# A change to a kernel

A Trainium2 kernel in raw Bass. Each change is traced through the code before it is run; then its result is given, and at the end why.

## The inputs

From the reference program:

~~~python
kernel_name = 'mk_seq_preln_d1_jaxref_r8_3541b8'
~~~

The reference program's inputs, by name, type and shape:

~~~text
L0_attn_x: float32 [16, 256, 128]
L0_attn_Wk: float32 [128, 128]
L0_attn_Wv: float32 [128, 128]
L0_attn_Wq: float32 [128, 128]
L0_attn_Wout: float32 [128, 128]
L0_attn_W0: float32 [128, 128]
L0_attn_W1: float32 [128, 128]
L0_attn_Wg_decay: float32 [1, 128]
L0_attn_bg_decay: float32 [1]
L0_attn_Wg_lr: float32 [1, 128]
L0_attn_bg_lr: float32 [1]
L0_attn_Wg_mom: float32 [1, 128]
L0_attn_bg_mom: float32 [1]
L0_ffn_Wr: float32 [128, 8]
L0_ffn_W1: float32 [8, 128, 512]
L0_ffn_W2: float32 [8, 512, 128]
~~~

## The kernel

This version passes the check below. Parts that the changes do not touch are left out, as marked.

~~~python
from contextlib import ExitStack
import numpy as np
import concourse.bass as bass
from concourse import mybir
ALU = mybir.AluOpType
ACT = mybir.ActivationFunctionType
F32 = mybir.dt.float32
BF16 = mybir.dt.bfloat16
I32 = mybir.dt.int32
U32 = mybir.dt.uint32
AX = mybir.AxisListType.X
P = 128
EPS = 1e-5
ERR_CLIP = 5.0
GRAD_CLIP = 1.0
SCALE = 2.0 / 512.0
CAP_FACTOR = 1.25
GROUP = 4
WK, WKT, WVT, WQ, W0T, W1N, W1T, WOT = range(8)
def build(nc: bass.Bass, x: bass.AP, wpack: bass.AP, wsmall: bass.AP, biases: bass.AP,
          w_up: bass.AP, w_down: bass.AP, out: bass.AP):
    T, D = x.shape
    E, _, F = w_up.shape
    assert D == P
    TILES = T // P
    NB = TILES // GROUP
    COLS = GROUP * P
    CAP = int(CAP_FACTOR * T / E)
    ST = CAP // P
    HALF = CAP // 2
    FC = F // P
    assert NB == 8 and E == 8 and CAP == ST * P and HALF <= 512 and FC == 4
    C_MEAN, C_VAR, C_D, C_ID = D, D + 1, D + 2, D + 2 + E
    ROW = C_ID + 1
    NO_SLOT = float(2 ** 20)
    NO_TOKEN = float(T)
    disp = nc.dram_tensor("disp", [E * CAP, ROW], F32, kind="Internal").ap()
    with ExitStack() as ctx:
        def sb(name, shape, dt=F32):
            return ctx.enter_context(nc.sbuf_tensor(name, shape, dt))
        def sem(name):
            return ctx.enter_context(nc.semaphore(name))
        bank = [ctx.enter_context(nc.psum_tensor(f"bank{i}", [P, 512], F32)) for i in range(8)]
        ident = sb("ident", [P, P])
        centre = sb("centre", [P, P])
# ... lines 46 to 58 left out
        xr = sb("xr", [P, TILES * P])
# ... lines 60 to 70 left out
        ds = sb("ds", [P, 2, COLS])
# ... lines 72 to 89 left out
        rows = sb("rows", [P, TILES, ROW])
# ... lines 91 to 102 left out
        rs2 = sb("rs2", [P, TILES])
        rs2p = sb("rs2p", [P, TILES])
        nmr2 = sb("nmr2", [P, TILES])
        empty = sb("empty", [P, ST, ROW])
        dr = sb("dr", [P, E, ST, ROW])
        ids = sb("ids", [P, 2, ST], I32)
        ve3 = sb("ve3", [P, ST])
        rs3 = sb("rs3", [P, 2, ST])
        tn = sb("tn", [P, CAP])
        tt = sb("tt", [P, CAP])
        dd = sb("dd", [P, ST, E])
        th = sb("th", [P, ST, E])
        den = sb("den", [P, ST, E])
        rat = sb("rat", [P, ST, E])
        esum = sb("esum", [P, ST])
        pm = sb("pm", [P, ST])
        w1r = sb("w1r", [P, 2, F])
        w2r = sb("w2r", [P, 2, FC, P])
        ht = sb("ht", [P, FC, CAP])
        orow = sb("orow", [P, 2, ST, P])
        warm = sb("warm", [P, 2])
        spare = sb("spare", [P, 5])
        def w(k):
            return wts[:, k * P:(k + 1) * P]
        def tile(t, g):
            return t[:, g * P:(g + 1) * P]
        names = """wts_loaded small_loaded ident_ready consts_ready zeros_ready dve_consts empty_ready disp_init
            mv_stat mv_ready veps_ready rstd_ready xn_ready xt_done xnt_ready copied pre_done sig_ready a1_ready
            at_done a1t_ready err_done clip_ready et_done ert_ready dw_done ds1_ready ds_ready d1_ready g1_done
            gt_done setup_mm setup_ready gates_mm gate_step gates_ready upd_step gt_ready g0_mm w0_ready w1_ready
            mz_mm mz_ready n2_ready z_done silu_ready o_done x1_ready x1t_done x1t_ready lg_done
            mx_ready d_ready cand_ready best_ready hot_ready count_ready pos_mm own_ready pos_ready slot_ready
            over_ready idx_ready stat2_done mv2_ready scattered ve2_ready rs2_ready nm_ready base_ready base_ready_v
            rows_ids ve3_ready rs3_ready tn_ready tt_mm tt_ready h_mm h_ready y_mm
            dd_ready th_ready den_ready rat_ready esum_ready pm_ready fin_ready warmed""".split()
        S = {n: sem(n) for n in names}
        x_loaded = [sem(f"x_loaded{i}") for i in range(2)]
        base_stored = [sem(f"base_stored{i}") for i in range(2)]
        dr_loaded = [sem(f"dr_loaded{i}") for i in range(2)]
        w1_loaded = [sem(f"w1_loaded{i}") for i in range(2)]
        w2_loaded = [sem(f"w2_loaded{i}") for i in range(2)]
        sent = [sem(f"sent{i}") for i in range(2)]
        def wait(eng, s, count):
            if isinstance(count, int) and count <= 0:
                return
            eng.wait_ge(S[s] if isinstance(s, str) else s, count)
        block = ctx.enter_context(nc.Block())
        @block.sync
        def _(sp):
            def load_x(i, c):
                if isinstance(i, int) and c < 2:
                    pass
                else:
                    sp.wait_ge(x_loaded[c % 2], 16 * (i + c // 2))
                b = 2 * i + c
                sp.dma_start(xr[:, bass.ds(COLS * b, COLS)].rearrange("p (g d) -> p g d", d=P),
                             x_view[:, bass.ds(GROUP * b, GROUP), :]).then_inc(x_loaded[c % 2], 16)
            x_view = x.rearrange("(n p) d -> p n d", p=P)
            out_view = out.rearrange("(n p) d -> p n d", p=P)
            load_x(0, 0)
            sp.dma_start(wts[:], wpack).then_inc(S["wts_loaded"], 16)
            load_x(0, 1)
            sp.dma_start(gw[:], wsmall).then_inc(S["small_loaded"], 16)
            sp.dma_start(gate_b[:], biases.to_broadcast([P, 3])).then_inc(S["small_loaded"], 16)
            with sp.Fori(0, NB // 2 - 1) as i:
                load_x(i, 2)
                load_x(i, 3)
            sp.wait_ge(S["empty_ready"], 2)
            with sp.Fori(0, E) as e:
                sp.dma_start(disp[bass.ds(CAP * e, CAP), :].rearrange("(p s) c -> p s c", s=ST),
                             empty[:]).then_inc(S["disp_init"], 16)
            def load_weights(i, c):
                e = 2 * i + c
                wait(sp, "h_mm", 2 * FC * (e - 1))
                sp.dma_start(w1r[:, c % 2, :], w_up[bass.ds(e, 1)].rearrange("e d f -> d (e f)")
                             ).then_inc(w1_loaded[c % 2], 16)
                wait(sp, "y_mm", e - 1)
                sp.dma_start(w2r[:, c % 2], w_down[bass.ds(e, 1)].rearrange("e (c p) d -> p (e c) d", p=P)
                             ).then_inc(w2_loaded[c % 2], 16)
            def load_rows(i, c):
                if not (isinstance(i, int) and c < 2):
                    sp.wait_ge(dr_loaded[c % 2], 16 * (i + c // 2))
                e = 2 * i + c
                sp.dma_start(dr[:, bass.ds(e, 1)].rearrange("p e s c -> p (e s c)"),
                             disp[bass.ds(CAP * e, CAP), :].rearrange("(p s) c -> p (s c)", s=ST)
                             ).then_inc(dr_loaded[c % 2], 16)
            load_weights(0, 0)
            load_weights(0, 1)
            sp.wait_ge(S["scattered"], 16 * TILES)
            load_rows(0, 0)
            load_rows(0, 1)
            with sp.Fori(0, E // 2 - 1) as i:
                load_rows(i, 2)
                load_rows(i, 3)
            def store_base(k0, n, made, count):
                sp.wait_ge(S[made], count)
                sp.dma_start(out_view[:, k0:k0 + n, :],
                             xr[:, k0 * P:(k0 + n) * P].rearrange("p (g d) -> p g d", d=P)
                             ).then_inc(base_stored[made == "base_ready"], 16)
            BT = TILES // 4
            store_base(0, BT, "base_ready", 1)
            store_base(2 * BT, 2 * BT, "base_ready_v", 1)
            store_base(BT, BT, "base_ready", 2)
            load_weights(0, 2)
            load_weights(0, 3)
            with sp.Fori(1, E // 2 - 1) as i:
                load_weights(i, 2)
                load_weights(i, 3)
            sp.wait_ge(base_stored[0], 16)
            sp.wait_ge(base_stored[1], 32)
            sp.wait_ge(sent[0], 16 * ST * E // 2)
            sp.wait_ge(sent[1], 16 * ST * E // 2)
        @block.gpsimd
        def _(pool):
            g = nc.gpsimd
            def carry(k):
                g.tensor_tensor(spare[:, k:k + 1], eps[:, 0:1], eps[:, 0:1], ALU.add)
            g.memset(ident[:], 0.0).then_inc(S["ident_ready"], 1)
# ... lines 221 to 245 left out
            def keep_xnt(i, c):
                b = 2 * i + c
                pool.wait_ge(S["xnt_ready"], b + 1)
                g.tensor_copy(xnt_all[:, bass.ds(COLS * b, COLS)], xnt[:]).then_inc(S["copied"], 1)
# ... lines 250 to 284 left out
            def base_scales(h):
                n = TILES // 2
                k = slice(n * h, n * (h + 1))
                wait(pool, "rs2_ready", h)
                g.tensor_tensor(veps[:], rows[:, k, C_VAR], eps[:], ALU.add).then_inc(S["ve2_ready"], 1)
                pool.wait_ge(S["ve2_ready"], h + 1)
                g.tensor_tensor(rs2[:, k], veps[:], neg_half[:], ALU.pow).then_inc(S["rs2_ready"], 1)
            def rstd_rows(i, c):
                e = 2 * i + c
                pool.wait_ge(dr_loaded[c % 2], 16 * (i + c // 2 + 1))
                wait(pool, "rs3_ready", e)
                g.tensor_tensor(ve3[:], dr[:, bass.ds(e, 1), :, C_VAR].rearrange("p e s -> p (e s)"), eps[:, 0:ST], ALU.add).then_inc(S["ve3_ready"], 1)
                pool.wait_ge(S["ve3_ready"], e + 1)
                wait(pool, "dd_ready", e - 1)
                wait(pool, "tn_ready", e - 1)
                g.tensor_tensor(rs3[:, c % 2, :], ve3[:], neg_half[:, 0:ST], ALU.pow).then_inc(S["rs3_ready"], 1)
            def send(i, c):
                e = 2 * i + c
                pool.wait_ge(S["fin_ready"], e + 1)
                carry(c % 2 if c < 2 else 3 + c % 2)
                for s in range(ST):
                    g.indirect_dma_start(
                        out, bass.IndirectOffsetOnAxis(ap=ids[:, c % 2, s:s + 1].bitcast(U32), axis=0),
                        orow[:, c % 2, s, :], None, bounds_check=T - 1, oob_is_err=False
                    ).then_inc(sent[c % 2], 16)
            base_scales(0)
            rstd_rows(0, 0)
            base_scales(1)
            rstd_rows(0, 1)
            rstd_rows(0, 2)
            pool.wait_ge(base_stored[0], 16)
            pool.wait_ge(base_stored[1], 32)
            send(0, 0)
            rstd_rows(0, 3)
            send(0, 1)
            with pool.Fori(1, E // 2 - 1) as i:
                for c in (0, 1):
                    rstd_rows(i, c + 2)
                    send(i, c)
            send(0, E - 2)
            send(0, E - 1)
        @block.scalar
        def _(act):
            a = nc.scalar
            def turn_xn(i, c):
                b = 2 * i + c
                act.wait_ge(S["xt_done"], b + 1)
                wait(act, "err_done", b)
                wait(act, "copied", b)
                a.activation(xnt[:], bank[0][:], ACT.Copy, accum_out=xsum[:, bass.ds(b, 1)]
                             ).then_inc(S["xnt_ready"], 1)
            def sigmoid(i, c):
                b = 2 * i + c
                act.wait_ge(S["pre_done"], b + 1)
                wait(act, "ds_ready", b - 1)
                a.activation(sg[:, c % 2], bank[1][:], ACT.Sigmoid).then_inc(S["sig_ready"], 1)
            def turn_a1(i, c):
                b = 2 * i + c
                act.wait_ge(S["at_done"], b + 1)
                wait(act, "err_done", b)
                a.activation(a1t[:], bank[2][:], ACT.Copy).then_inc(S["a1t_ready"], 1)
            def turn_err(i, c):
                b = 2 * i + c
                act.wait_ge(S["et_done"], b + 1)
                wait(act, "dw_done", b)
                a.activation(ert[:], bank[4][:], ACT.Copy).then_inc(S["ert_ready"], 1)
# ... lines 351 to 369 left out
            def silu(i, c):
                b = 2 * i + c
                act.wait_ge(S["z_done"], b + 1)
                wait(act, "o_done", b)
                a.activation(st[:], bank[0][:], ACT.Silu).then_inc(S["silu_ready"], 1)
            def turn_x1(i, c):
                b = 2 * i + c
                act.wait_ge(S["x1t_done"], b + 1)
                wait(act, "lg_done", b)
                a.activation(x1t[:], bank[2][:], ACT.Copy).then_inc(S["x1t_ready"], 1)
            def base_rows(h):
                act.wait_ge(S["nm_ready"], 3)
                for k in range(TILES // 4 * h, TILES // 4 * (h + 1)):
                    ins = a.activation(tile(xr, k), rows[:, k, 0:D], ACT.Identity, bias=nmr2[:, k:k + 1],
                                       scale=rs2p[:, k:k + 1])
                ins.then_inc(S["base_ready"], 1)
            silu(0, 0)
            silu(0, 1)
# ... lines 388 to 390 left out
                    silu(i, c + 2)
            turn_x1(0, NB - 2)
            turn_x1(0, NB - 1)
            def turn_t(i, c):
                e = 2 * i + c
                act.wait_ge(S["tt_mm"], e + 1)
                wait(act, "h_mm", 2 * FC * e)
                a.activation(tt[:, 0:4 * P], bank[6][:], ACT.Copy)
                a.activation(tt[:, 4 * P:], bank[7][:, 0:P], ACT.Copy).then_inc(S["tt_ready"], 1)
            def relu(i, c):
                e = 2 * i + c
                for k in range(2 * FC):
                    half, f = divmod(k, FC)
                    act.wait_ge(S["h_mm"], 2 * FC * e + k + 1)
                    if k == 0:
                        wait(act, "y_mm", e)
                    a.activation(ht[:, f, half * HALF:(half + 1) * HALF], bank[k % 4][:, 0:HALF], ACT.Relu
                                 ).then_inc(S["h_ready"], 1)
            def tanh(i, c):
                e = 2 * i + c
                act.wait_ge(S["dd_ready"], e + 1)
                wait(act, "rat_ready", e)
                a.activation(th[:], dd[:], ACT.Tanh, scale=0.5).then_inc(S["th_ready"], 1)
            base_rows(0)
            turn_t(0, 0)
            tanh(0, 0)
            relu(0, 0)
            base_rows(1)
            turn_t(0, 1)
            tanh(0, 1)
            relu(0, 1)
# ... lines 422 to 433 left out
        def _(dve):
            v = nc.vector
            def carry():
                v.memset(spare[:, 2:3], 0.0)
# ... lines 438 to 459 left out
            def make_a1(i, c):
                b = 2 * i + c
                dve.wait_ge(S["sig_ready"], b + 1)
                wait(dve, "g1_done", b - 1)
                wait(dve, "ds_ready", b - 1)
                v.tensor_tensor(a1[:, c % 2], bank[1][:], sg[:, c % 2], ALU.mult).then_inc(S["a1_ready"], 1)
            def make_d1(i, c):
                b = 2 * i + c
                dve.wait_ge(S["dw_done"], b + 1)
                dve.wait_ge(S["ds_ready"], b + 1)
                wait(dve, "gt_done", b)
                v.tensor_tensor(d1[:], bank[5][:], ds[:, c % 2], ALU.mult).then_inc(S["d1_ready"], 1)
            def clip_err(i, c):
                b = 2 * i + c
                dve.wait_ge(S["err_done"], b + 1)
                wait(dve, "g1_done", b)
                v.tensor_scalar(er[:], bank[3][:], ERR_CLIP, -ERR_CLIP, ALU.min, ALU.max
                                ).then_inc(S["clip_ready"], 1)
# ... lines 478 to 525 left out
            LIMIT = GRAD_CLIP / SCALE
# ... lines 527 to 546 left out
            def router(i, c):
                b = 2 * i + c
                lg = bank[3][:, 0:GROUP * E].rearrange("p (g e) -> p g e", e=E)
                ps = bank[4][:, 0:GROUP * E].rearrange("p (g e) -> p g e", e=E)
                d = rows[:, bass.ds(GROUP * b, GROUP), C_D:C_D + E]
                def wide(t):
                    return t[:].rearrange("p (g o) -> p g o", o=1).to_broadcast([P, GROUP, E])
                def s0():
                    dve.wait_ge(S["lg_done"], b + 1)
                    v.reduce_max(mx[:], lg, AX).then_inc(S["mx_ready"], 1)
                def s1():
                    dve.wait_ge(S["mx_ready"], b + 1)
                    v.tensor_tensor(d, lg, wide(mx), ALU.subtract).then_inc(S["d_ready"], 1)
                def s2():
                    dve.wait_ge(S["d_ready"], b + 1)
                    v.scalar_tensor_tensor(
                        out=cand[:], in0=d, scalar=0.0,
                        in1=rank[:].rearrange("p (o e) -> p o e", o=1).to_broadcast([P, GROUP, E]),
                        op0=ALU.is_ge, op1=ALU.mult).then_inc(S["cand_ready"], 1)
                def s3():
                    dve.wait_ge(S["cand_ready"], b + 1)
                    v.reduce_max(best[:], cand[:], AX).then_inc(S["best_ready"], 1)
                def s4():
                    dve.wait_ge(S["best_ready"], b + 1)
                    v.tensor_tensor(hot[:, c % 2, 1:, :], cand[:], wide(best), ALU.is_equal
                                    ).then_inc(S["hot_ready"], 1)
                def s5():
                    dve.wait_ge(S["hot_ready"], b + 1)
                    with nc.allow_low_precision("counts up to 32 are exact in bfloat16"):
                        v.reduce_sum(hot[:, 1 - c % 2, 0, :], hot[:, c % 2].rearrange("p g e -> p e g"), AX
                                     ).then_inc(S["count_ready"], 1)
                def s6():
                    dve.wait_ge(S["pos_mm"], b + 1)
                    v.tensor_tensor(own[:], ps, hot[:, c % 2, 1:, :], ALU.mult).then_inc(S["own_ready"], 1)
                def s7():
                    dve.wait_ge(S["own_ready"], b + 1)
                    v.reduce_sum(pos[:], own[:], AX).then_inc(S["pos_ready"], 1)
                def s8():
                    dve.wait_ge(S["pos_ready"], b + 1)
                    v.scalar_tensor_tensor(out=slot[:], in0=best[:], scalar=-float(CAP), in1=pos[:],
                                           op0=ALU.mult, op1=ALU.add).then_inc(S["slot_ready"], 1)
                    v.tensor_scalar(over[:], pos[:], float(CAP), NO_SLOT, ALU.is_ge, ALU.mult
                                    ).then_inc(S["over_ready"], 1)
                def s9():
                    dve.wait_ge(S["over_ready"], b + 1)
                    v.scalar_tensor_tensor(out=idx[:, bass.ds(GROUP * b, GROUP)], in0=slot[:],
                                           scalar=float(E * CAP), in1=over[:], op0=ALU.add, op1=ALU.add
                                           ).then_inc(S["idx_ready"], 1)
                return [s0, s1, s2, s3, s4, s5, s6, s7, s8, s9]
# ... lines 596 to 598 left out
                    def step():
                        if k == 0:
                            dve.wait_ge(S["x1_ready"], b + 1)
                            wait(dve, "mv2_ready", 2 * b)
                            carry()
                        ins = v.bn_stats(stat2[:, k, :], rows[:, bass.ds(GROUP * b + k, 1), 0:D
                                                              ].rearrange("p a d -> p (a d)"))
                        if k == GROUP - 1:
                            ins.then_inc(S["stat2_done"], 1)
                    return step
                def aggr(k):
                    def step():
                        if k == 0:
                            dve.wait_ge(S["stat2_done"], b + 1)
                            carry()
                        ins = v.bn_aggr(mv2[:, k, :], stat2[:, k, :])
                        if k == GROUP - 1:
                            ins.then_inc(S["mv2_ready"], 1)
                    return step
                def put():
                    dve.wait_ge(S["mv2_ready"], 2 * b + 1)
                    v.tensor_copy(rows[:, bass.ds(GROUP * b, GROUP), C_MEAN:C_VAR + 1], mv2[:]
                                  ).then_inc(S["mv2_ready"], 1)
                return [one(k) for k in range(GROUP)], [aggr(k) for k in range(GROUP)] + [put]
            def second(i, c, last=False):
                r = router(i, c - 1)
                s, g = stats2(i, c)
                for step in (r[0], s[0], r[1], s[1], r[2], s[2], r[3], s[3], r[4], g[0], r[5], g[1], r[6], g[2],
                             r[7], g[3], r[8], g[4], r[9]):
                    step()
                if not last:
                    add_x(i, c + 1)
# ... lines 631 to 639 left out
            second(0, NB - 1, last=True)
            for step in router(0, NB - 1):
                step()
            def base_rows():
                for h in range(2):
                    k = slice(TILES // 2 * h, TILES // 2 * (h + 1))
                    dve.wait_ge(S["rs2_ready"], h + 1)
                    v.tensor_scalar(rs2p[:, k], rs2[:, k], 1.0, None, ALU.add).then_inc(S["nm_ready"], 1)
                    v.scalar_tensor_tensor(out=nmr2[:, k], in0=rs2[:, k], scalar=-1.0, in1=rows[:, k, C_MEAN],
                                           op0=ALU.mult, op1=ALU.mult).then_inc(S["nm_ready"], 2)
                    if h == 0:
                        norm_rows(0, 0)
                        scaled(0, 0)
                dve.wait_ge(S["nm_ready"], 6)
                for k in range(TILES // 2, TILES):
                    ins = v.tensor_scalar(tile(xr, k), rows[:, k, 0:D], rs2p[:, k:k + 1], nmr2[:, k:k + 1],
                                          ALU.mult, ALU.add)
                ins.then_inc(S["base_ready_v"], 1)
            def of(e, part):
                return dr[:, bass.ds(e, 1), :, part].rearrange("p e s c -> p (e s) c")
            def norm_rows(i, c):
                e = 2 * i + c
                dve.wait_ge(S["rs3_ready"], e + 1)
                wait(dve, "tt_mm", e)
                row = of(e, slice(0, ROW))
                for s in range(ST):
                    ins = v.tensor_scalar(tn[:, s * P:(s + 1) * P], row[:, s, 0:D], row[:, s, C_MEAN:C_MEAN + 1],
                                          rs3[:, c % 2, s:s + 1], ALU.subtract, ALU.mult)
                ins.then_inc(S["tn_ready"], 1)
            def scaled(i, c):
                e = 2 * i + c
                wait(dve, "th_ready", e)
                v.tensor_tensor(dd[:], of(e, slice(C_D, C_D + E)),
                                rs3[:, c % 2].rearrange("p (s o) -> p s o", o=1).to_broadcast([P, ST, E]),
                                ALU.mult).then_inc(S["dd_ready"], 1)
            def pmax(i, c):
                e = 2 * i + c
                dve.wait_ge(S["th_ready"], e + 1)
                v.tensor_scalar(den[:], th[:], -1.0, 1.0, ALU.mult, ALU.add).then_inc(S["den_ready"], 1)
                dve.wait_ge(S["den_ready"], e + 1)
                v.reciprocal(rat[:], den[:]).then_inc(S["rat_ready"], 1)
                dve.wait_ge(S["rat_ready"], e + 1)
                v.scalar_tensor_tensor(out=den[:], in0=th[:], scalar=1.0, in1=rat[:], op0=ALU.add,
                                       op1=ALU.mult).then_inc(S["esum_ready"], 1)
                dve.wait_ge(S["esum_ready"], 2 * e + 1)
                v.reduce_sum(esum[:], den[:], AX).then_inc(S["esum_ready"], 1)
                dve.wait_ge(S["esum_ready"], 2 * e + 2)
                v.reciprocal(pm[:], esum[:]).then_inc(S["pm_ready"], 1)
            def finish(i, c, first):
                e = 2 * i + c
                if not first:
                    dve.wait_ge(sent[c % 2], 16 * ST * (i + c // 2))
                v.tensor_copy(ids[:, c % 2].rearrange("p (s o) -> p s o", o=1),
                              of(e, slice(C_ID, C_ID + 1)).bitcast(I32))
                dve.wait_ge(S["y_mm"], e + 1)
                dve.wait_ge(S["pm_ready"], e + 1)
                row = of(e, slice(0, ROW))
                for s in range(ST):
                    y = bank[4][:, s * P:(s + 1) * P] if s < 4 else bank[5][:, 0:P]
                    ins = v.scalar_tensor_tensor(out=orow[:, c % 2, s, :], in0=y, scalar=pm[:, s:s + 1],
                                                 in1=row[:, s, 0:D], op0=ALU.mult, op1=ALU.add)
                ins.then_inc(S["fin_ready"], 1)
            def expert(i, c, first=False, last=False):
                if not last:
                    norm_rows(i, c + 1)
                pmax(i, c)
                if not last:
                    scaled(i, c + 1)
                finish(i, c, first)
            base_rows()
            expert(0, 0, first=True)
            expert(0, 1, first=True)
            with dve.Fori(0, E // 2 - 2) as i:
# ... lines 713 to 717 left out
        def _(pe):
            t = nc.tensor
            def turn(dst, src, n=GROUP):
                for k in range(n):
                    ins = t.transpose(tile(dst, k), tile(src, k), ident[:])
                return ins
            def turn_xn(i, c):
                b = 2 * i + c
                pe.wait_ge(S["xn_ready"], b + 1)
                wait(pe, "xnt_ready", b)
                turn(bank[0], xn[:, c % 2]).then_inc(S["xt_done"], 1)
# ... lines 729 to 735 left out
            def turn_a1(i, c):
                b = 2 * i + c
                pe.wait_ge(S["a1_ready"], b + 1)
                wait(pe, "a1t_ready", b)
                turn(bank[2], a1[:, c % 2]).then_inc(S["at_done"], 1)
# ... lines 741 to 748 left out
            def turn_err(i, c):
                b = 2 * i + c
                pe.wait_ge(S["clip_ready"], b + 1)
                wait(pe, "ert_ready", b)
                turn(bank[4], er).then_inc(S["et_done"], 1)
# ... lines 754 to 760 left out
            def grad1(i, c):
                for k in range(GROUP):
                    ins = t.matmul(bank[6][:, 0:P], tile(er, k), tile(a1[:, c % 2], k), start=False, stop=False,
                                   skip_group_check=True)
                ins.then_inc(S["g1_done"], 1)
# ... lines 766 to 818 left out
            def hidden(i, c):
                b = 2 * i + c
                wait(pe, "silu_ready", b)
                t.matmul(bank[0][:], mz[:], xnt_all[:, bass.ds(COLS * b, COLS)], start=True, stop=True
                         ).then_inc(S["z_done"], 1)
# ... lines 824 to 830 left out
            def turn_x1(i, c):
                b = 2 * i + c
                pe.wait_ge(S["x1_ready"], b + 1)
                wait(pe, "x1t_ready", b)
                for k in range(GROUP):
                    ins = t.transpose(tile(bank[2], k), x1_tile(i, c, k), ident[:])
                ins.then_inc(S["x1t_done"], 1)
            def x1_tile(i, c, k):
                return rows[:, GROUP * (2 * i + c) + k, 0:D]
# ... lines 840 to 846 left out
            def positions(i, c):
                b = 2 * i + c
                pe.wait_ge(S["hot_ready"], b + 1)
                wait(pe, "count_ready", b)
                wait(pe, "own_ready", b)
                ps = bank[4][:, 0:GROUP * E]
                h = hot[:, c % 2]
                t.matmul(ps, upper[:], h[:, 1:, :].rearrange("p g e -> p (g e)"), start=True, stop=False)
                for k in range(GROUP):
                    n = GROUP - k
                    ins = t.matmul(ps[:, k * E:].rearrange("p (g e) -> p g e", e=E), ones[:],
                                   h[:, k:k + 1, :].to_broadcast([P, n, E]), start=False,
                                   stop=(k == GROUP - 1))
                ins.then_inc(S["pos_mm"], 1)
# ... lines 861 to 873 left out
                if b + 2 < NB:
                    hidden(0, b + 2)
            positions(0, NB - 1)
            def turn_t(i, c):
                e = 2 * i + c
                pe.wait_ge(S["tn_ready"], e + 1)
                wait(pe, "tt_ready", e)
                for s in range(ST):
                    o = tile(bank[6], s) if s < 4 else bank[7][:, 0:P]
                    ins = t.transpose(o, tile(tn, s), ident[:])
                ins.then_inc(S["tt_mm"], 1)
            def layer1(i, c):
                e = 2 * i + c
                pe.wait_ge(S["tt_ready"], e + 1)
                pe.wait_ge(w1_loaded[c % 2], 16 * (i + c // 2 + 1))
                for k in range(2 * FC):
                    half, f = divmod(k, FC)
                    if k >= 4:
                        pe.wait_ge(S["h_ready"], 2 * FC * e + k - 3)
                    t.matmul(bank[k % 4][:, 0:HALF], w1r[:, c % 2, f * P:(f + 1) * P],
                             tt[:, half * HALF:(half + 1) * HALF], start=True, stop=True
                             ).then_inc(S["h_mm"], 1)
            def layer2(i, c):
                e = 2 * i + c
                pe.wait_ge(S["h_ready"], 2 * FC * (e + 1))
                pe.wait_ge(w2_loaded[c % 2], 16 * (i + c // 2 + 1))
                wait(pe, "fin_ready", e)
                for s in range(ST):
                    y = tile(bank[4], s) if s < 4 else bank[5][:, 0:P]
                    for f in range(FC):
                        ins = t.matmul(y, ht[:, f, s * P:(s + 1) * P], w2r[:, c % 2, f, :],
                                       start=(f == 0), stop=(f == FC - 1))
                ins.then_inc(S["y_mm"], 1)
            turn_t(0, 0)
            with pe.Fori(0, E // 2 - 1) as i:
                for c in (0, 1):
                    layer1(i, c)
                    turn_t(i, c + 1)
                    layer2(i, c)
            layer1(0, E - 2)
            turn_t(0, E - 1)
            layer2(0, E - 2)
            layer1(0, E - 1)
            layer2(0, E - 1)
def kernel(**inputs):
    import concourse.bacc as bacc
    from concourse.bass_utils import run_bass_kernel_spmd
    a = {k.removeprefix("L0_"): np.asarray(v) for k, v in inputs.items()}
    x = a["attn_x"]
    Wk, Wv, Wq, Wout, W0, W1 = (a["attn_" + n] for n in ("Wk", "Wv", "Wq", "Wout", "W0", "W1"))
    arrays = {
        "x": np.ascontiguousarray(x.reshape(-1, x.shape[-1])),
        "wpack": np.ascontiguousarray(np.concatenate([Wk, Wk.T, Wv.T, Wq, W0.T, W1, W1.T, Wout.T], axis=1)),
        "wsmall": np.ascontiguousarray(np.concatenate(
            [a["attn_Wg_decay"].T, a["attn_Wg_lr"].T, a["attn_Wg_mom"].T, a["ffn_Wr"]], axis=1)),
        "biases": np.concatenate([a["attn_bg_decay"], a["attn_bg_lr"], a["attn_bg_mom"]])[None, :],
        "w_up": np.ascontiguousarray(a["ffn_W1"]),
        "w_down": np.ascontiguousarray(a["ffn_W2"]),
    }
    nc = bacc.Bacc("TRN2", target_bir_lowering=False, num_devices=1)
    args = [nc.dram_tensor(f"in_{n}", v.shape, mybir.dt.from_np(v.dtype), kind="ExternalInput").ap()
            for n, v in arrays.items()]
    y = nc.dram_tensor("out_y", arrays["x"].shape, F32, kind="ExternalOutput").ap()
    build(nc, *args, y)
    r = run_bass_kernel_spmd(nc, [{f"in_{n}": v for n, v in arrays.items()}], core_ids=[0])
    return r.results[0]["out_y"].reshape(x.shape)
~~~

## The check

Each version is built for the chip and then run in the instruction-level simulator with its race detector on. The run must end, and the outputs must be finite and agree with the reference within bounds. A version can fail by a data race, a semaphore race, a deadlock, NaN or inf, wrong values, a read of memory that it has not written, or a refusal by the build. The simulator fills memory that was never written with NaN and refuses most reads of bytes that still belong to an earlier tile.

## Change 1, to the kernel above

~~~diff
--- before.py
+++ after.py
@@ -6,6 +6,7 @@
 ACT = mybir.ActivationFunctionType
 F32 = mybir.dt.float32
 BF16 = mybir.dt.bfloat16
+F32R = mybir.dt.float32r
 I32 = mybir.dt.int32
 U32 = mybir.dt.uint32
 AX = mybir.AxisListType.X
@@ -29,6 +30,7 @@
     ST = CAP // P
     HALF = CAP // 2
     FC = F // P
+    BT = TILES // 4
     assert NB == 8 and E == 8 and CAP == ST * P and HALF <= 512 and FC == 4
     C_MEAN, C_VAR, C_D, C_ID = D, D + 1, D + 2, D + 2 + E
     ROW = C_ID + 1
@@ -105,25 +107,30 @@
         nmr2 = sb("nmr2", [P, TILES])
         empty = sb("empty", [P, ST, ROW])
         dr = sb("dr", [P, E, ST, ROW])
+        w1_in = dr[:].rearrange("p e s c -> p (e s c)")[:, 0:E * F]
         ids = sb("ids", [P, 2, ST], I32)
         ve3 = sb("ve3", [P, ST])
         rs3 = sb("rs3", [P, 2, ST])
-        tn = sb("tn", [P, CAP])
-        tt = sb("tt", [P, CAP])
+        tt_hi = sb("tt_hi", [P, CAP])
+        tt_lo = sb("tt_lo", [P, CAP])
         dd = sb("dd", [P, ST, E])
         th = sb("th", [P, ST, E])
         den = sb("den", [P, ST, E])
         rat = sb("rat", [P, ST, E])
         esum = sb("esum", [P, ST])
         pm = sb("pm", [P, ST])
-        w1r = sb("w1r", [P, 2, F])
-        w2r = sb("w2r", [P, 2, FC, P])
+        yscale = sb("yscale", [P, ST])
+        w1_hi = sb("w1_hi", [P, E, F])
+        w1_lo = sb("w1_lo", [P, E, F])
+        w2 = sb("w2", [P, E, FC, P])
         ht = sb("ht", [P, FC, CAP])
         orow = sb("orow", [P, 2, ST, P])
         warm = sb("warm", [P, 2])
         spare = sb("spare", [P, 5])
         def w(k):
             return wts[:, k * P:(k + 1) * P]
+        def f32r(ap):
+            return ap.bitcast(F32R)
         def tile(t, g):
             return t[:, g * P:(g + 1) * P]
         names = """wts_loaded small_loaded ident_ready consts_ready zeros_ready dve_consts empty_ready disp_init
@@ -133,14 +140,12 @@
             mz_mm mz_ready n2_ready z_done silu_ready o_done x1_ready x1t_done x1t_ready lg_done
             mx_ready d_ready cand_ready best_ready hot_ready count_ready pos_mm own_ready pos_ready slot_ready
             over_ready idx_ready stat2_done mv2_ready scattered ve2_ready rs2_ready nm_ready base_ready base_ready_v
-            rows_ids ve3_ready rs3_ready tn_ready tt_mm tt_ready h_mm h_ready y_mm
+            rows_ids ve3_ready rs3_ready w_up_loaded w_down_loaded centred hi_ready lo_ready tt_mm tt_hi_ready
+            tt_lo_ready h_mm h_ready y_mm base_stored yscale_ready
             dd_ready th_ready den_ready rat_ready esum_ready pm_ready fin_ready warmed""".split()
         S = {n: sem(n) for n in names}
         x_loaded = [sem(f"x_loaded{i}") for i in range(2)]
-        base_stored = [sem(f"base_stored{i}") for i in range(2)]
         dr_loaded = [sem(f"dr_loaded{i}") for i in range(2)]
-        w1_loaded = [sem(f"w1_loaded{i}") for i in range(2)]
-        w2_loaded = [sem(f"w2_loaded{i}") for i in range(2)]
         sent = [sem(f"sent{i}") for i in range(2)]
         def wait(eng, s, count):
             if isinstance(count, int) and count <= 0:
@@ -167,18 +172,12 @@
             with sp.Fori(0, NB // 2 - 1) as i:
                 load_x(i, 2)
                 load_x(i, 3)
+            sp.dma_start(w1_in.rearrange("p (e f) -> p e f", f=F), w_up.rearrange("e d f -> d e f")).then_inc(S["w_up_loaded"], 16)
+            sp.dma_start(w2[:], w_down.rearrange("e (c p) d -> p e c d", p=P)).then_inc(S["w_down_loaded"], 16)
             sp.wait_ge(S["empty_ready"], 2)
             with sp.Fori(0, E) as e:
                 sp.dma_start(disp[bass.ds(CAP * e, CAP), :].rearrange("(p s) c -> p s c", s=ST),
                              empty[:]).then_inc(S["disp_init"], 16)
-            def load_weights(i, c):
-                e = 2 * i + c
-                wait(sp, "h_mm", 2 * FC * (e - 1))
-                sp.dma_start(w1r[:, c % 2, :], w_up[bass.ds(e, 1)].rearrange("e d f -> d (e f)")
-                             ).then_inc(w1_loaded[c % 2], 16)
-                wait(sp, "y_mm", e - 1)
-                sp.dma_start(w2r[:, c % 2], w_down[bass.ds(e, 1)].rearrange("e (c p) d -> p (e c) d", p=P)
-                             ).then_inc(w2_loaded[c % 2], 16)
             def load_rows(i, c):
                 if not (isinstance(i, int) and c < 2):
                     sp.wait_ge(dr_loaded[c % 2], 16 * (i + c // 2))
@@ -186,30 +185,24 @@
                 sp.dma_start(dr[:, bass.ds(e, 1)].rearrange("p e s c -> p (e s c)"),
                              disp[bass.ds(CAP * e, CAP), :].rearrange("(p s) c -> p (s c)", s=ST)
                              ).then_inc(dr_loaded[c % 2], 16)
-            load_weights(0, 0)
-            load_weights(0, 1)
+            sp.wait_ge(S["centred"], E)
             sp.wait_ge(S["scattered"], 16 * TILES)
             load_rows(0, 0)
             load_rows(0, 1)
             with sp.Fori(0, E // 2 - 1) as i:
                 load_rows(i, 2)
                 load_rows(i, 3)
-            def store_base(k0, n, made, count):
+            def store_base(q, made, count):
+                k0 = BT * q
                 sp.wait_ge(S[made], count)
-                sp.dma_start(out_view[:, k0:k0 + n, :],
-                             xr[:, k0 * P:(k0 + n) * P].rearrange("p (g d) -> p g d", d=P)
-                             ).then_inc(base_stored[made == "base_ready"], 16)
-            BT = TILES // 4
-            store_base(0, BT, "base_ready", 1)
-            store_base(2 * BT, 2 * BT, "base_ready_v", 1)
-            store_base(BT, BT, "base_ready", 2)
-            load_weights(0, 2)
-            load_weights(0, 3)
-            with sp.Fori(1, E // 2 - 1) as i:
-                load_weights(i, 2)
-                load_weights(i, 3)
-            sp.wait_ge(base_stored[0], 16)
-            sp.wait_ge(base_stored[1], 32)
+                sp.dma_start(out_view[:, k0:k0 + BT, :],
+                             xr[:, k0 * P:(k0 + BT) * P].rearrange("p (g d) -> p g d", d=P)
+                             ).then_inc(S["base_stored"], 16)
+            store_base(0, "base_ready", 1)
+            store_base(1, "base_ready_v", 1)
+            store_base(2, "base_ready_v", 2)
+            store_base(3, "base_ready", 2)
+            sp.wait_ge(S["base_stored"], 16 * 4)
             sp.wait_ge(sent[0], 16 * ST * E // 2)
             sp.wait_ge(sent[1], 16 * ST * E // 2)
         @block.gpsimd
@@ -295,25 +288,24 @@
                 wait(pool, "rs3_ready", e)
                 g.tensor_tensor(ve3[:], dr[:, bass.ds(e, 1), :, C_VAR].rearrange("p e s -> p (e s)"), eps[:, 0:ST], ALU.add).then_inc(S["ve3_ready"], 1)
                 pool.wait_ge(S["ve3_ready"], e + 1)
-                wait(pool, "dd_ready", e - 1)
-                wait(pool, "tn_ready", e - 1)
+                wait(pool, "yscale_ready", e - 1)
                 g.tensor_tensor(rs3[:, c % 2, :], ve3[:], neg_half[:, 0:ST], ALU.pow).then_inc(S["rs3_ready"], 1)
+            def send_tile(c, s):
+                g.indirect_dma_start(
+                    out, bass.IndirectOffsetOnAxis(ap=ids[:, c % 2, s:s + 1].bitcast(U32), axis=0),
+                    orow[:, c % 2, s, :], None, bounds_check=T - 1, oob_is_err=False
+                ).then_inc(sent[c % 2], 16)
             def send(i, c):
-                e = 2 * i + c
-                pool.wait_ge(S["fin_ready"], e + 1)
-                carry(c % 2 if c < 2 else 3 + c % 2)
+                pool.wait_ge(S["fin_ready"], ST * (2 * i + c + 1))
+                carry(c % 2 if c < 2 else 3)
                 for s in range(ST):
-                    g.indirect_dma_start(
-                        out, bass.IndirectOffsetOnAxis(ap=ids[:, c % 2, s:s + 1].bitcast(U32), axis=0),
-                        orow[:, c % 2, s, :], None, bounds_check=T - 1, oob_is_err=False
-                    ).then_inc(sent[c % 2], 16)
+                    send_tile(c, s)
             base_scales(0)
+            base_scales(1)
             rstd_rows(0, 0)
-            base_scales(1)
             rstd_rows(0, 1)
             rstd_rows(0, 2)
-            pool.wait_ge(base_stored[0], 16)
-            pool.wait_ge(base_stored[1], 32)
+            pool.wait_ge(S["base_stored"], 16 * 4)
             send(0, 0)
             rstd_rows(0, 3)
             send(0, 1)
@@ -322,7 +314,9 @@
                     rstd_rows(i, c + 2)
                     send(i, c)
             send(0, E - 2)
-            send(0, E - 1)
+            for s in range(ST):
+                pool.wait_ge(S["fin_ready"], ST * (E - 1) + s + 1)
+                send_tile(E - 1, s)
         @block.scalar
         def _(act):
             a = nc.scalar
@@ -377,9 +371,15 @@
                 act.wait_ge(S["x1t_done"], b + 1)
                 wait(act, "lg_done", b)
                 a.activation(x1t[:], bank[2][:], ACT.Copy).then_inc(S["x1t_ready"], 1)
-            def base_rows(h):
-                act.wait_ge(S["nm_ready"], 3)
-                for k in range(TILES // 4 * h, TILES // 4 * (h + 1)):
+            def weights_hi(i, c):
+                e = 2 * i + c
+                act.wait_ge(S["centred"], e + 1)
+                a.activation(f32r(w1_hi[:, bass.ds(e, 1), :]),
+                             bank[6 + c][:].rearrange("p (o f) -> p o f", o=1), ACT.Copy
+                             ).then_inc(S["hi_ready"], 1)
+            def base_rows(q, made):
+                act.wait_ge(S["nm_ready"], made)
+                for k in range(BT * q, BT * (q + 1)):
                     ins = a.activation(tile(xr, k), rows[:, k, 0:D], ACT.Identity, bias=nmr2[:, k:k + 1],
                                        scale=rs2p[:, k:k + 1])
                 ins.then_inc(S["base_ready"], 1)
@@ -391,19 +391,22 @@
                     silu(i, c + 2)
             turn_x1(0, NB - 2)
             turn_x1(0, NB - 1)
+            with act.Fori(0, E // 2) as i:
+                for c in (0, 1):
+                    weights_hi(i, c)
             def turn_t(i, c):
                 e = 2 * i + c
                 act.wait_ge(S["tt_mm"], e + 1)
                 wait(act, "h_mm", 2 * FC * e)
-                a.activation(tt[:, 0:4 * P], bank[6][:], ACT.Copy)
-                a.activation(tt[:, 4 * P:], bank[7][:, 0:P], ACT.Copy).then_inc(S["tt_ready"], 1)
+                a.activation(f32r(tt_hi[:, 0:4 * P]), bank[6][:], ACT.Copy)
+                a.activation(f32r(tt_hi[:, 4 * P:]), bank[7][:, 0:P], ACT.Copy).then_inc(S["tt_hi_ready"], 1)
             def relu(i, c):
                 e = 2 * i + c
                 for k in range(2 * FC):
                     half, f = divmod(k, FC)
                     act.wait_ge(S["h_mm"], 2 * FC * e + k + 1)
                     if k == 0:
-                        wait(act, "y_mm", e)
+                        wait(act, "y_mm", ST * e)
                     a.activation(ht[:, f, half * HALF:(half + 1) * HALF], bank[k % 4][:, 0:HALF], ACT.Relu
                                  ).then_inc(S["h_ready"], 1)
             def tanh(i, c):
@@ -411,11 +414,11 @@
                 act.wait_ge(S["dd_ready"], e + 1)
                 wait(act, "rat_ready", e)
                 a.activation(th[:], dd[:], ACT.Tanh, scale=0.5).then_inc(S["th_ready"], 1)
-            base_rows(0)
+            base_rows(0, 3)
             turn_t(0, 0)
             tanh(0, 0)
             relu(0, 0)
-            base_rows(1)
+            base_rows(3, 6)
             turn_t(0, 1)
             tanh(0, 1)
             relu(0, 1)
@@ -640,34 +643,38 @@
             second(0, NB - 1, last=True)
             for step in router(0, NB - 1):
                 step()
-            def base_rows():
-                for h in range(2):
-                    k = slice(TILES // 2 * h, TILES // 2 * (h + 1))
-                    dve.wait_ge(S["rs2_ready"], h + 1)
-                    v.tensor_scalar(rs2p[:, k], rs2[:, k], 1.0, None, ALU.add).then_inc(S["nm_ready"], 1)
-                    v.scalar_tensor_tensor(out=nmr2[:, k], in0=rs2[:, k], scalar=-1.0, in1=rows[:, k, C_MEAN],
-                                           op0=ALU.mult, op1=ALU.mult).then_inc(S["nm_ready"], 2)
-                    if h == 0:
-                        norm_rows(0, 0)
-                        scaled(0, 0)
-                dve.wait_ge(S["nm_ready"], 6)
-                for k in range(TILES // 2, TILES):
+            def weights_lo(i, c):
+                e = 2 * i + c
+                dve.wait_ge(S["hi_ready"], e + 1)
+                v.tensor_tensor(f32r(w1_lo[:, bass.ds(e, 1), :]),
+                                bank[6 + c][:].rearrange("p (o f) -> p o f", o=1), w1_hi[:, bass.ds(e, 1), :],
+                                ALU.subtract).then_inc(S["lo_ready"], 1)
+            with dve.Fori(0, E // 2) as i:
+                for c in (0, 1):
+                    weights_lo(i, c)
+            def base_scales(h):
+                k = slice(TILES // 2 * h, TILES // 2 * (h + 1))
+                dve.wait_ge(S["rs2_ready"], h + 1)
+                v.tensor_scalar(rs2p[:, k], rs2[:, k], 1.0, None, ALU.add).then_inc(S["nm_ready"], 1)
+                v.scalar_tensor_tensor(out=nmr2[:, k], in0=rs2[:, k], scalar=-1.0, in1=rows[:, k, C_MEAN],
+                                       op0=ALU.mult, op1=ALU.mult).then_inc(S["nm_ready"], 2)
+                dve.wait_ge(S["nm_ready"], 3 * (h + 1))
+            def base_rows(q):
+                for k in range(BT * q, BT * (q + 1)):
                     ins = v.tensor_scalar(tile(xr, k), rows[:, k, 0:D], rs2p[:, k:k + 1], nmr2[:, k:k + 1],
                                           ALU.mult, ALU.add)
                 ins.then_inc(S["base_ready_v"], 1)
             def of(e, part):
                 return dr[:, bass.ds(e, 1), :, part].rearrange("p e s c -> p (e s) c")
-            def norm_rows(i, c):
+            def rest_t(i, c):
+                e = 2 * i + c
+                dve.wait_ge(S["tt_hi_ready"], e + 1)
+                v.tensor_tensor(f32r(tt_lo[:, 0:4 * P]), bank[6][:], tt_hi[:, 0:4 * P], ALU.subtract)
+                v.tensor_tensor(f32r(tt_lo[:, 4 * P:]), bank[7][:, 0:P], tt_hi[:, 4 * P:], ALU.subtract
+                                ).then_inc(S["tt_lo_ready"], 1)
+            def scaled(i, c):
                 e = 2 * i + c
                 dve.wait_ge(S["rs3_ready"], e + 1)
-                wait(dve, "tt_mm", e)
-                row = of(e, slice(0, ROW))
-                for s in range(ST):
-                    ins = v.tensor_scalar(tn[:, s * P:(s + 1) * P], row[:, s, 0:D], row[:, s, C_MEAN:C_MEAN + 1],
-                                          rs3[:, c % 2, s:s + 1], ALU.subtract, ALU.mult)
-                ins.then_inc(S["tn_ready"], 1)
-            def scaled(i, c):
-                e = 2 * i + c
                 wait(dve, "th_ready", e)
                 v.tensor_tensor(dd[:], of(e, slice(C_D, C_D + E)),
                                 rs3[:, c % 2].rearrange("p (s o) -> p s o", o=1).to_broadcast([P, ST, E]),
@@ -685,28 +692,35 @@
                 v.reduce_sum(esum[:], den[:], AX).then_inc(S["esum_ready"], 1)
                 dve.wait_ge(S["esum_ready"], 2 * e + 2)
                 v.reciprocal(pm[:], esum[:]).then_inc(S["pm_ready"], 1)
+                dve.wait_ge(S["pm_ready"], e + 1)
+                wait(dve, "fin_ready", ST * e)
+                v.tensor_tensor(yscale[:], pm[:], rs3[:, c % 2], ALU.mult).then_inc(S["yscale_ready"], 1)
             def finish(i, c, first):
                 e = 2 * i + c
                 if not first:
                     dve.wait_ge(sent[c % 2], 16 * ST * (i + c // 2))
                 v.tensor_copy(ids[:, c % 2].rearrange("p (s o) -> p s o", o=1),
                               of(e, slice(C_ID, C_ID + 1)).bitcast(I32))
-                dve.wait_ge(S["y_mm"], e + 1)
-                dve.wait_ge(S["pm_ready"], e + 1)
+                dve.wait_ge(S["yscale_ready"], e + 1)
                 row = of(e, slice(0, ROW))
                 for s in range(ST):
                     y = bank[4][:, s * P:(s + 1) * P] if s < 4 else bank[5][:, 0:P]
-                    ins = v.scalar_tensor_tensor(out=orow[:, c % 2, s, :], in0=y, scalar=pm[:, s:s + 1],
-                                                 in1=row[:, s, 0:D], op0=ALU.mult, op1=ALU.add)
-                ins.then_inc(S["fin_ready"], 1)
+                    dve.wait_ge(S["y_mm"], ST * e + s + 1)
+                    v.scalar_tensor_tensor(out=orow[:, c % 2, s, :], in0=y, scalar=yscale[:, s:s + 1],
+                                           in1=row[:, s, 0:D], op0=ALU.mult, op1=ALU.add
+                                           ).then_inc(S["fin_ready"], 1)
             def expert(i, c, first=False, last=False):
-                if not last:
-                    norm_rows(i, c + 1)
                 pmax(i, c)
                 if not last:
+                    rest_t(i, c + 1)
                     scaled(i, c + 1)
                 finish(i, c, first)
-            base_rows()
+            base_scales(0)
+            base_rows(1)
+            rest_t(0, 0)
+            base_scales(1)
+            base_rows(2)
+            scaled(0, 0)
             expert(0, 0, first=True)
             expert(0, 1, first=True)
             with dve.Fori(0, E // 2 - 2) as i:
@@ -874,47 +888,55 @@
                 if b + 2 < NB:
                     hidden(0, b + 2)
             positions(0, NB - 1)
-            def turn_t(i, c):
-                e = 2 * i + c
-                pe.wait_ge(S["tn_ready"], e + 1)
-                wait(pe, "tt_ready", e)
+            pe.wait_ge(S["w_up_loaded"], 16)
+            def centre_w(i, c):
+                e = 2 * i + c
+                wait(pe, "lo_ready", e - 1)
+                t.matmul(bank[6 + c % 2][:], centre[:], w1_in[:, bass.ds(F * e, F)],
+                         start=True, stop=True).then_inc(S["centred"], 1)
+            centre_w(0, 0)
+            centre_w(0, 1)
+            with pe.Fori(0, E // 2 - 1) as i:
+                centre_w(i, 2)
+                centre_w(i, 3)
+            def turn_t(e):
+                pe.wait_ge(dr_loaded[e % 2], 16 * (e // 2 + 1))
+                wait(pe, "tt_lo_ready", e)
                 for s in range(ST):
                     o = tile(bank[6], s) if s < 4 else bank[7][:, 0:P]
-                    ins = t.transpose(o, tile(tn, s), ident[:])
+                    ins = t.transpose(o, dr[:, e, s, 0:D], ident[:])
                 ins.then_inc(S["tt_mm"], 1)
-            def layer1(i, c):
-                e = 2 * i + c
-                pe.wait_ge(S["tt_ready"], e + 1)
-                pe.wait_ge(w1_loaded[c % 2], 16 * (i + c // 2 + 1))
+            def layer1(e):
+                pe.wait_ge(S["tt_lo_ready"], e + 1)
                 for k in range(2 * FC):
                     half, f = divmod(k, FC)
                     if k >= 4:
                         pe.wait_ge(S["h_ready"], 2 * FC * e + k - 3)
-                    t.matmul(bank[k % 4][:, 0:HALF], w1r[:, c % 2, f * P:(f + 1) * P],
-                             tt[:, half * HALF:(half + 1) * HALF], start=True, stop=True
-                             ).then_inc(S["h_mm"], 1)
-            def layer2(i, c):
-                e = 2 * i + c
-                pe.wait_ge(S["h_ready"], 2 * FC * (e + 1))
-                pe.wait_ge(w2_loaded[c % 2], 16 * (i + c // 2 + 1))
-                wait(pe, "fin_ready", e)
+                    cols, o = slice(half * HALF, (half + 1) * HALF), bank[k % 4][:, 0:HALF]
+                    hi, lo = f32r(tile(w1_hi[:, e], f)), f32r(tile(w1_lo[:, e], f))
+                    t.matmul(o, hi, f32r(tt_hi[:, cols]), start=True, stop=False)
+                    t.matmul(o, lo, f32r(tt_hi[:, cols]), start=False, stop=False)
+                    t.matmul(o, hi, f32r(tt_lo[:, cols]), start=False, stop=True).then_inc(S["h_mm"], 1)
+            def layer2(e):
                 for s in range(ST):
+                    if s == 0:
+                        pe.wait_ge(S["h_ready"], 2 * FC * e + FC)
+                    if (s + 1) * P > HALF >= s * P:
+                        pe.wait_ge(S["h_ready"], 2 * FC * (e + 1))
+                    wait(pe, "fin_ready", ST * (e - 1) + s + 1)
                     y = tile(bank[4], s) if s < 4 else bank[5][:, 0:P]
                     for f in range(FC):
-                        ins = t.matmul(y, ht[:, f, s * P:(s + 1) * P], w2r[:, c % 2, f, :],
+                        ins = t.matmul(y, ht[:, f, s * P:(s + 1) * P], w2[:, e, f, :],
                                        start=(f == 0), stop=(f == FC - 1))
-                ins.then_inc(S["y_mm"], 1)
-            turn_t(0, 0)
-            with pe.Fori(0, E // 2 - 1) as i:
-                for c in (0, 1):
-                    layer1(i, c)
-                    turn_t(i, c + 1)
-                    layer2(i, c)
-            layer1(0, E - 2)
-            turn_t(0, E - 1)
-            layer2(0, E - 2)
-            layer1(0, E - 1)
-            layer2(0, E - 1)
+                    ins.then_inc(S["y_mm"], 1)
+            pe.wait_ge(S["lo_ready"], E)
+            turn_t(0)
+            pe.wait_ge(S["w_down_loaded"], 16)
+            for e in range(E):
+                layer1(e)
+                if e + 1 < E:
+                    turn_t(e + 1)
+                layer2(e)
 def kernel(**inputs):
     import concourse.bacc as bacc
     from concourse.bass_utils import run_bass_kernel_spmd
~~~

### Trace

1. The diff in order.
   - Names: F32R added, BT moved up.
   - Buffers: `w1_in` aliases `dr`. `tt_hi`/`tt_lo` replace `tn`/`tt`. Resident `w1_hi`, `w1_lo`, `w2` replace the two-slot weights. `yscale` is new.
   - Semaphores: `w_up_loaded`, `w_down_loaded`, `centred`, `hi_ready`, `lo_ready`, `tt_hi_ready`, `tt_lo_ready`, `yscale_ready`, and one `base_stored`.
   - SP: whole-weight loads, a `centred` wait before `load_rows`, four quarter stores.
   - Pool: `rstd_rows` waits on `yscale_ready`; sends count `fin_ready` in units of ST; the last expert is sent tile by tile.
   - ACT: `weights_hi` on banks 6/7, `base_rows` for quarters 0 and 3, `turn_t` into `tt_hi`.
   - DVE: `weights_lo`, quarters 1 and 2, `rest_t`, `yscale`, per-tile `finish`.
   - PE: `centre_w`, raw-row `turn_t`, three-matmul `layer1`, per-tile `layer2` on banks 4/5.

2. Sizes. NB = 8 and GROUP = 4 give TILES = 32 and T = 4096. E = 8 gives CAP = 640, ST = 5, HALF = 320, FC = 4, F = 512 and ROW = 139. `dr` holds 8·5·139 = 5560 floats per partition and `w1_in` takes 4096, so the alias fits. The weight buffers grow by about 40 KiB; the complete SBUF total cannot be formed from the printed lines.

3. Can rows land in `dr` while `w1_in` is still read? PE waits `w_up_loaded` ≥ 16 before the first centring. SP runs `sp.wait_ge(S["centred"], E)` before `load_rows`. Each of the eight centring matmuls adds one on completion, so all reads have ended at 8. The alias is ordered.

4. Banks 6/7 during centring. Experts 0 and 1 use 6 and 7 without a `lo_ready` wait. Expert 2 reuses 6 at `lo_ready` ≥ 1, after expert 0; expert 7 reuses 7 at ≥ 6, after expert 5. ACT waits `centred` e+1, and DVE waits `hi_ready` e+1, so their reads of one bank are serial. PE waits `lo_ready` 8 before `turn_t(0)`. This handoff holds. The earlier readers of bank 7 are in left-out lines, and nothing is inferred about them.

5. Is the arithmetic preserved? Rows are no longer centred, but `centre` multiplies the weights, so the centring moves into them, given that `centre` is the centring matrix its name says. ReLU commutes with the positive factor rs3, and `yscale` = pm·rs3 restores it. hi·hi + lo·hi + hi·lo drops only lo·lo. F32R operands of the matmul are all written through `f32r(...)` outputs, each before its read. No value fault appears here.

6. Base rows. `nm_ready` reaches 3 for half 0 and DVE waits there; half 1 takes it to 6. ACT quarter 0 waits 3 and quarter 3 waits 6. DVE quarters 1 and 2 follow its own waits at 3 and 6. SP stores 0, 1, 2, 3 on `base_ready` 1, `base_ready_v` 1 and 2, `base_ready` 2: each names the right producer. All four stores sum to 64, and only the full 64 is awaited, so partial DMA increments are harmless.

7. Could the new order deadlock? DVE runs `rest_t(0,0)` before `base_scales(1)`. That needs ACT's first `turn_t`, which needs `tt_mm` 1, reached after row loads and `lo_ready` 8. Pool supplies both `rs2_ready` values before any rstd. ACT's `tanh(0,0)` then gets `dd_ready` 1 from DVE. `rest_t(0,1)` needs ACT quarter 3, whose wait of 6 was already served. Pool's rstd for expert 2 waits `yscale_ready` 1, from `pmax(0,0)`. A middle trip, expert 4, waits 3; the last, expert 7, waits 6. None of these depends on its own successor.

8. Overwrites of `rs3`, `tt_lo`, `ht`. `yscale` is DVE's last read of an rs3 slot, after `scaled`, so e-1 counts expert e-2. ACT's `turn_t` waits `h_mm` 8e, and DVE's `rest_t` follows `tt_hi_ready` e+1, so layer 1 has finished with both halves. The next transpose waits `tt_lo_ready`. For `ht`, ACT waits `y_mm` 5e; PE's tiles 0 and 1 end at column 256, inside the first 320, and tile 2 (256 to 384) waits for all eight h increments. These are sound.

9. Sends. Expert e waits fin 5(e+1). The last expert waits 36 to 40, one for each tile, and its slot is 7 % 2 = 1. `ids` is copied before the fin increments on DVE, whose queue the Trainium skill describes as strict FIFO. Counts at the tail: 16·5·4 = 320 for each `sent`, matching SP.

10. Now `layer2` against `finish`. PE ends each tile with `ins.then_inc(S["y_mm"], 1)`, and DVE runs `dve.wait_ge(S["y_mm"], ST * e + s + 1)` before reading `bank[4][:, s * P:(s + 1) * P]`. Does anything keep PE off bank 4 during that read? At e = 0, s = 0, the count becomes 1 and DVE may read columns 0 to 127 of bank 4. PE's next tile has `wait(pe, "fin_ready", ST * (e - 1) + s + 1)` = -5+2 = -3, skipped, and its h wait is already met for s = 1. It writes columns 128 to 255 of bank 4. Neither access waits on the other.

11. Are disjoint columns enough? The bytes differ, but both operands cover all 128 partitions of the same 2 KiB bank. The Trainium skill's PSUM page says TensorE writing and VectorE reading one bank and quadrant at once is a collision even for disjoint columns, and tells kernels to guard by bank. The removed code incremented `y_mm` once after all five tiles, so DVE began only when PE had finished with banks 4 and 5. That ordering has gone.

12. Does a later expert close it? At e = 1, s = 0, PE waits `fin_ready` ≥ 1, which means only that tile 0 of expert 0 was read. DVE may be reading tile 1 of expert 0 in bank 4 while PE writes tile 0 of expert 1 there. The same holds at e = 7 with `fin_ready` ≥ 31. Bank 5 alone is safe, holding one tile. So bank 4 is unordered both within an expert and across experts.

13. Weighing. The weight staging, arithmetic and semaphore counts trace clean. The one fault is unordered PE writes and DVE reads of bank 4, first possible at expert 0 between tiles 0 and 1. Byte ranges are ordered tile by tile, so the failure rests on the detector judging whole PSUM banks. The forecast is a PSUM bank conflict.

Verdict before the run: it fails with a data race (chance of passing: 24 in 100).

### Result

The version failed with a data race.

~~~text
PsumBankConflict: PSUM bank conflict (core 0): DVE READ(bank4) and the earlier PE WRITE(bank4) both use PSUM bank 4, partitions 0-31, and nothing orders them: the earlier instruction is PE instruction #499 and engine DVE is only synchronized with PE instructions through #487.
Prior Instruction I-2426 :  PE Matmult out=[dt.float32@bank4_set+384:[[512, 128], [1, 128]]] in=[dt.float32@w2_set+384:[[4096, 128], [1, 128]], dt.float32@ht_set+2304:[[2560, 128], [1, 128]]] start_tensor_calc=False stop_tensor_calc=True tile_size=(128, 128) tile_position=(0, 0)  update:S[y_mm]++1
Current Instruction I-1574 : DVE TensorScalarPtr wait:S[y_mm]>=1 out=[dt.float32@orow_set:[[1280, 128], [1, 128]]] in=[dt.float32@bank4_set:[[512, 128], [1, 128]], dt.float32@yscale_set:[[5, 128], [1, 1]], dt.float32@dr_set:[[5560, 128], [1, 128]]] op0=AluOpType.mult reverse0=False op1=AluOpType.add reverse1=False apply_transpose=False is_tensor_scalar_addr=False is_scalar_tensor_tensor=True is_tensor_tensor_scan=False negate_second_output=False  update:S[fin_ready]++1
~~~

## Trying a fix

Steps 10 and 11 found it: I-1574 reads bank 4 at `y_mm` 1, unordered with I-2426, PE #499, writing tile 3 at column 384; DVE is synchronized only through #487. Step 12's case matches. Consecutive tiles need different banks, each reused only after its `fin_ready` count.

~~~diff
--- before.py
+++ after.py
@@ -705,5 +705,5 @@
                 row = of(e, slice(0, ROW))
                 for s in range(ST):
-                    y = bank[4][:, s * P:(s + 1) * P] if s < 4 else bank[5][:, 0:P]
+                    y = bank[4 + (c + s) % 2][:, 0:P]
                     dve.wait_ge(S["y_mm"], ST * e + s + 1)
                     v.scalar_tensor_tensor(out=orow[:, c % 2, s, :], in0=y, scalar=yscale[:, s:s + 1],
@@ -924,6 +924,6 @@
                     if (s + 1) * P > HALF >= s * P:
                         pe.wait_ge(S["h_ready"], 2 * FC * (e + 1))
-                    wait(pe, "fin_ready", ST * (e - 1) + s + 1)
-                    y = tile(bank[4], s) if s < 4 else bank[5][:, 0:P]
+                    wait(pe, "fin_ready", ST * e + s - 1)
+                    y = bank[4 + (e + s) % 2][:, 0:P]
                     for f in range(FC):
                         ins = t.matmul(y, ht[:, f, s * P:(s + 1) * P], w2[:, e, f, :],
~~~

With n = 5e + s, both sides choose bank 4 + n % 2, since c has e's parity. PE waits for n - 1 finished tiles, which covers tile n - 2, the bank's previous user. DVE still waits for n + 1 in `y_mm`. The new mutual waits do not cycle: `rest_t` for the next expert needs only its transpose, issued before this `layer2`. No space is added. Left-out earlier users of banks 6 and 7 remain the main risk. Chance of passing: 88 in 100.

The patched version passed the check.

The run confirms that a bank change at each tile, with PE held for count n - 1 before tile n, satisfies the check; the patched version was not run on a chip. It cures the fault and keeps the per-tile signals. It gives up PE's freedom to fill expert 0's later tiles without waiting: PE can now be at most two tiles ahead of DVE's reads. The two hunks were tested only together. The message shows the case of step 10, within expert 0, and not the one across experts of step 12, which follows from the code. `rest_t` waits for `tt_hi_ready`, so it needs ACT's copy besides the transpose; that copy waits for `h_mm` of this expert's layer 1, and PE issues both before this `layer2`, so the waits still do not cycle.

## Why change 1 failed

The rule that decides the case is in the Trainium skill's PSUM page: a PE write and a DVE read of one bank and quadrant must be ordered, whatever the columns. Before the change, one increment after all five tiles, DVE's wait for `e + 1`, and PE's `wait(pe, "fin_ready", e)` supplied that order in both directions.

On a chip (not run) the output could be wrong: that page reports error 1004 and mostly wrong reads when two such accesses overlap in time.

The trace in hindsight. The forecast was right. Steps 10 and 11 decided it. The run settles the doubt of step 13, whether the detector judges whole banks. Step 12's cross-expert overlap lacks the same bank order; the patched version closes it too, by counting tiles across experts on `fin_ready`. Step 4 left bank 7's earlier readers open on left-out lines, and step 5 took the contents of `centre` from its name; the patched version passed with both as they were.

To carry over. When a change splits one completion signal into per-tile signals, check which tiles share a PSUM bank and quadrant: the wait must cover every PE write there that is not held back until the read is done, and before each write PE must wait for every earlier read there, not only for reads of the same columns.
